# A change to a kernel

A Trainium2 kernel in raw Bass. Each change is traced through the code before it is run; then its result is given, and at the end why.

## The inputs

From the reference program:

~~~python
kernel_name = 'mk_adaln_d1_jaxref_r8_563a82'
_drawn_inputs = setup_inputs
def setup_inputs(seed: int=0):
    np.random.seed(seed)
    _w = jnp.asarray
    def _L0_attn_setup():
        import jax, jax.numpy as jnp
        import numpy as np
        D_HEAD = 64
        MASK_FILL = -1000000.0
        key = jax.random.key(seed)
        ks = jax.random.split(key, 5)
        batch, seq, d_model, n_heads, d_head = (4, 256, 128, 16, D_HEAD)
        bound_qkv = float(np.sqrt(6.0 / (d_model + n_heads * d_head)))
        bound_out = float(np.sqrt(6.0 / (d_head + n_heads * d_model)))
        return {'resid': jax.random.normal(ks[0], (batch, seq, d_model), dtype=jnp.float32), 'W_Q': jax.random.uniform(ks[1], (d_model, n_heads, d_head), jnp.float32, -bound_qkv, bound_qkv), 'W_K': jax.random.uniform(ks[2], (d_model, n_heads, d_head), jnp.float32, -bound_qkv, bound_qkv), 'W_V': jax.random.uniform(ks[3], (d_model, n_heads, d_head), jnp.float32, -bound_qkv, bound_qkv), 'W_out': jax.random.uniform(ks[4], (d_head, n_heads, d_model), jnp.float32, -bound_out, bound_out), 'b_out': jnp.zeros((d_model,), dtype=jnp.float32)}
    _L0_attn_in = _L0_attn_setup()
    def _L0_ffn_setup():
        import jax, jax.numpy as jnp
        import numpy as np
        from jax import lax
        D = 128
        H = 512
        E = 8
        TOPK = 2
        key = jax.random.key(seed)
        ks = jax.random.split(key, 7)
        s = 0.02
        return {'x': jax.random.normal(ks[0], (2, 256, D), dtype=jnp.float32), 'W1': jax.random.normal(ks[1], (E, D, H), dtype=jnp.float32) * s, 'b1': jnp.zeros((E, H), dtype=jnp.float32), 'W2': jax.random.normal(ks[2], (E, H, D), dtype=jnp.float32) * s, 'b2': jnp.zeros((E, D), dtype=jnp.float32), 'Wr': jax.random.normal(ks[3], (D, E), dtype=jnp.float32) * s, 'br': jnp.zeros((E,), dtype=jnp.float32)}
    _L0_ffn_in = _L0_ffn_setup()
    _L0_c = _w((lambda *s: np.random.randn(*s).astype(np.float32) * 0.05)(16, 128))
    _L0_wmod = _w((lambda *s: np.random.randn(*s).astype(np.float32) * 0.05)(128, 6 * 128) * 128 ** (-0.5))
    _d = {'L0_attn_resid': _L0_attn_in['resid'], 'L0_attn_W_Q': _L0_attn_in['W_Q'], 'L0_attn_W_K': _L0_attn_in['W_K'], 'L0_attn_W_V': _L0_attn_in['W_V'], 'L0_attn_W_out': _L0_attn_in['W_out'], 'L0_attn_b_out': _L0_attn_in['b_out'], 'L0_ffn_W1': _L0_ffn_in['W1'], 'L0_ffn_b1': _L0_ffn_in['b1'], 'L0_ffn_W2': _L0_ffn_in['W2'], 'L0_ffn_b2': _L0_ffn_in['b2'], 'L0_ffn_Wr': _L0_ffn_in['Wr'], 'L0_ffn_br': _L0_ffn_in['br'], 'L0_c': _L0_c, 'L0_wmod': _L0_wmod}
    _x0 = _d['L0_attn_resid']
    _d['L0_attn_resid'] = jax.random.normal(jax.random.fold_in(jax.random.key(seed), 1), (16, 512, 128), dtype=_x0.dtype)
    del _x0
    return _d
def setup_inputs(seed=0):
    import zlib
    import numpy as np
    out = dict(_drawn_inputs(seed))
    spreads = {'L0_attn_b_out': (0.0, 0.338),
     'L0_ffn_b1': (0.0, 0.8),
     'L0_ffn_b2': (0.0, 0.487),
     'L0_ffn_br': (0.0, 0.46)}
    factors = {'L0_attn_W_Q': 8.0,
     'L0_attn_W_K': 8.0,
     'L0_attn_W_V': 4.134,
     'L0_attn_W_out': 4.081,
     'L0_ffn_W1': 5.97,
     'L0_ffn_W2': 5.39,
     'L0_ffn_Wr': 3.655}
    for name, (base, spread) in spreads.items():
        noise = np.random.default_rng([zlib.crc32(name.encode()), seed]).standard_normal(out[name].shape)
        drawn = base * np.exp(spread * noise) if base else spread * noise
        out[name] = jnp.asarray(drawn.astype(out[name].dtype))
    for name, factor in factors.items():
        out[name] = (out[name] * factor).astype(out[name].dtype)
    return out
~~~

## The kernel

This version passes the check below. Parts that the changes do not touch are left out, as marked.

~~~python
from contextlib import ExitStack
import concourse.bass as bass
from concourse import mybir
F32 = mybir.dt.float32
F32R = mybir.dt.float32r
ALU = mybir.AluOpType
ACT = mybir.ActivationFunctionType
AX = mybir.AxisListType
ds = bass.ds
P = 128
EPS = 1e-5
NEG = -1e30
# ... lines 13 to 16 left out
ROW_AT = {3: 0, 2: 512, 0: 896, 1: 1024}
ROW_IN_BANK = {3: 0, 2: 0, 0: 384, 1: 0}
# ... lines 19 to 30 left out
AHEAD = [[], [2, 3], [2, 3], [2, 3], [2, 3], [2], [], [2]]
def ahead_before(e):
    return sum(len(AHEAD[i]) for i in range(e))
def adaln_moe_kernel(nc, resid, W_Q, W_K, W_V, W_out, b_out, W1, b1, W2, b2, Wr, br, c_in, wmod, out):
    B, S, D = resid.shape
    NH, DH = W_Q.shape[1], W_Q.shape[2]
    E, _, H = W1.shape
    NT = S // P
    NP = NH // 2
    HC = H // P
    QK = NH * DH
    SCALE = float(DH) ** -0.5
    assert D == P and S == 512 and DH == 64 and NP == 8 and E == 8 and HC == 4 and B >= 4
    with ExitStack() as ctx:
        def sb(name, shape, dt=F32, at=ctx):
            return at.enter_context(nc.sbuf_tensor(name, shape, dt))
        def sem(name):
            return ctx.enter_context(nc.semaphore(name))
# ... lines 49 to 53 left out
        S_BANK = [s_banks[0:2], s_banks[2:4], [spare, g_bank]]
# ... lines 55 to 72 left out
        def pair(per, b, p):
            return per * NP * b + per * p
        def wait_alone(engine, semaphore, count):
            engine.wait_ge(semaphore, count)
            engine.nop(nofuse=True)
# ... lines 78 to 82 left out
        def batches_from_middle(engine, front, rear, middle):
# ... lines 84 to 88 left out
            def onward(b, first, last):
                rear(b, middle, first, last)
                for p in range(middle + 1, NP):
# ... lines 92 to 100 left out
            upto(B - 1, False, True)
            onward(B - 1, False, True)
        def turned(u, first_bank):
            two = banks[:, first_bank:first_bank + 2, :]
            if u < 2:
                return (probs_T[:, u, 0:1024].rearrange("p (j a s) -> p j a s", a=2, s=DH),
                        two.rearrange("p a (j s) -> p j a s", s=DH))
            return (probs_T[:, :, 1024:1280].rearrange("p h (r a s) -> p h r a s", a=2, s=DH),
                    two[:, :, 0:256].rearrange("p a (h r s) -> p h r a s", h=2, s=DH))
        side = banks[:, 4:6, 256:512].rearrange("p a (t s) -> p t a s", s=DH)
        def in_halves(x):
            return x.rearrange("p (t a s) -> p t a s", a=2, s=DH)
        def before(b, p):
            return (b, p - 1) if p > 0 else (b - 1, NP - 1)
        def two_before(b, p):
            return before(*before(b, p))
        def three_before(b, p):
            return before(*two_before(b, p))
        def after(b, p):
            return (b, p + 1) if p < NP - 1 else (b + 1, 0)
        x_in = sem("x_in")
        with ExitStack() as pa:
            def sa(name, shape, dt=F32):
                return sb(name, shape, dt, pa)
            wq = [sa("wq_hi", [P, QK], F32R), sa("wq_lo", [P, QK], F32R)]
            wk = [sa("wk_hi", [P, QK], F32R), sa("wk_lo", [P, QK], F32R)]
            wv = [sa("wv_hi", [P, QK], F32R), sa("wv_lo", [P, QK], F32R)]
            q_hi2 = sa("q_hi2", [P, 2, S], F32R)
            q_lo2 = sa("q_lo2", [P, 2, S], F32R)
            k_hi2 = sa("k_hi2", [P, 2, S], F32R)
            k_lo2 = sa("k_lo2", [P, 2, S], F32R)
            wo = [sa("wo_hi", [P, NP, D], F32R), sa("wo_lo", [P, NP, D], F32R)]
            probs_T = sa("probs_T", [P, 2, HEAD_COLS])
            attn_T = sa("attn_T", [P, S])
            o_part = sa("o_part", [P, S])
            mask_w = sa("mask_w", [P, 512])
            z_hi = sa("z_hi", [P, NP, S], F32R)
            z_lo = sa("z_lo", [P, NP, S], F32R)
            v_sb = sa("v_sb", [P, NT, QK])
            probs = sa("probs", [P, 2, 2, HEAD_COLS])
        with ExitStack() as pb:
            def sbb(name, shape, dt=F32):
                return sb(name, shape, dt, pb)
            assert QK == 2 * H and H == S and H == HC * D and 2 * HEAD_COLS == 5 * H
            w1_hi = sbb("w1_hi", [P, E, H], F32R)
            w1_lo = sbb("w1_lo", [P, E, H], F32R)
            w2_hi = sbb("w2_hi", [P, E, HC, D], F32R)
            w2_lo = sbb("w2_lo", [P, E, HC, D], F32R)
            hidden = sbb("hidden", [P, 2, HC, S])
            hid_lo = sbb("hid_lo", [P, 2, HC, S], F32R)
            hid_hi = sbb("hid_hi", [P, 2, HC, S], F32R)
            w_rows = sbb("w_rows", [P, E, S])
            y_w = sbb("y_w", [P, S])
            acc = sbb("acc", [P, S])
            def sa(name, shape, dt=F32):
                return sb(name, shape, dt, pb)
            h_hi = sa("h_hi", [P, S], F32R)
            h_lo = sa("h_lo", [P, S], F32R)
            bo_col = sa("bo_col", [P, 1])
# ... lines 160 to 165 stand in the diff
            wmod_sb = zv[:, 0:6 * D]
            c_rows = zv[0:B, 1024:1024 + D]
            b1_rows = zv[0:E * HC, 1152:1152 + P]
            b2_rows = zv[0:E, 1600:1600 + D]
            c_cols = zv[:, 1280:1280 + B]
            e_c = zv[:, 1312:1312 + B]
            e1_c = zv[:, 1344:1344 + B]
            sig_c = zv[:, 1376:1376 + B]
            silu_c = zv[:, 1408:1408 + B]
            g_sign = [hidden[:, 1, 1, 0:B], hidden[:, 1, 1, 32:32 + B]]
            g_mag = [hidden[:, 1, 1, 64:64 + B], hidden[:, 1, 1, 96:96 + B]]
            flat_w = [tuple(w[:, :] for w in pair_w) for pair_w in (wq, wk, wv)]
            flat_w.append(tuple(w[:, :, :].rearrange("p n d -> p (n d)") for w in wo))
            w_raw = sa("w_raw", [P, E, H])
            logits = sa("logits", [P, NT, E])
            logits_T = sa("logits_T", [P, P])
            top = sa("top", [P, NT, E])
            chosen = sa("chosen", [P, NT, E])
            shifted = sa("shifted", [P, NT, E])
            expd = sa("expd", [P, NT, E])
            kept = sa("kept", [P, NT, E])
            w_now = sa("w_now", [P, NT, E])
            w_sum = sa("w_sum", [P, NT])
            w_rsum = sa("w_rsum", [P, NT])
            w_T = sa("w_T", [NT * E, P])
            w_kept = nc.dram_tensor("w_kept", [B, E, S], F32)
            acc_gated = sa("acc_gated", [P, S])
            y_result = sa("y_result", [P, NT, D])
# ... lines 194 to 238 left out
            exp_c = sem("exp_c")
            dve_chain = sem("dve_chain")
            c_ok = sem("c_ok")
            silu_ok = sem("silu_ok")
            mod_ok = sem("mod_ok")
            mod_ps = sem("mod_ps")
            gates_ok = sem("gates_ok")
            b_ok = sem("b_ok")
            w_split = sem("w_split")
            first_rounded = sem("first_rounded")
            first_split = sem("first_split")
            qk_ps = sem("qk_ps")
            s_ps = sem("s_ps")
            t_ps = sem("t_ps")
            z_ps = sem("z_ps")
            v_ps = sem("v_ps")
            lnT_ps = sem("lnT_ps")
            o_ps = sem("o_ps")
            oT_ps = sem("oT_ps")
            q_hi = sem("q_hi")
            k_hi = sem("k_hi")
            t_act = sem("t_act")
            p_exp = sem("p_exp")
            v_done = sem("v_done")
            h_full = sem("h_full")
            h_rounded = sem("h_rounded")
# ... lines 265 to 270 stand in the diff
            rden = sem("rden")
            z_done = sem("z_done")
            ln_stat = sem("ln_stat")
            ln_mv = sem("ln_mv")
            ln_xn = sem("ln_xn")
            h_rest = sem("h_rest")
            o_gated = sem("o_gated")
            x_mid = sem("x_mid")
            p_norm = sem("p_norm")
            ln_eps = sem("ln_eps")
            ln_rstd = sem("ln_rstd")
            with nc.Block() as block:
                @block.sync
                def _(sp):
                    def body(b, first, last):
                        if not last:
                            sp.wait_ge(x_in, 16 * b + 16)
                            sp.dma_start(x_all[:, ds((b + 1) * NT, NT), :],
                                         resid[ds(b + 1, 1)].rearrange("b (t p) d -> p (b t) d", p=P))\
                                .then_inc(x_in, 16)
                    sp.dma_start(c_rows, c_in).then_inc(load_c, 16)
                    sp.dma_start(x_all[:, 0:NT, :], resid[0].rearrange("(t p) d -> p t d", p=P)).then_inc(x_in, 16)
                    sp.dma_start(wmod_sb, wmod).then_inc(load_mod, 16)
                    for i, src in enumerate((W_Q, W_K)):
                        sp.dma_start(raw_w[i][:, 0:P], src.rearrange("d h c -> d (h c)")[:, 0:P]).then_inc(load_first[i], 16)
                    sp.dma_start(b1_rows, b1.rearrange("e (c p) -> (e c) p", p=P)).then_inc(load_b, 16)
# ... lines 297 to 338 left out
                def _(pool):
                    def inv_std(b):
                        wait_alone(pool, ln_mv, NT * b + NT)
                        pool.tensor_scalar(var_eps[:, :], meanvar[:, :, 1], EPS, 1.0, ALU.add, ALU.mult)\
# ... lines 343 to 357 left out
                    for half in range(2):
                        pool.dma_start(raw_wo[half * DH:(half + 1) * DH, :].rearrange("p (n d) -> p n d", n=NP),
                                       wo_v[half]).then_inc(load_w[3], 16)
                    pool.dma_start(bo_col[:, :], b_out.rearrange("(d o) -> d o", o=1)).then_inc(load_kept, 16)
                    pool.dma_start(br_b[:, :], br.partition_broadcast(P)).then_inc(load_kept, 16)
                    pool.dma_start(wr_sb[:, :], Wr).then_inc(load_kept, 16)
                    pool.wait_ge(load_kept, 48)
                    def router_inv_std(b):
                        wait_alone(pool, r_mv, NT * b + NT)
                        pool.tensor_scalar(var_eps[:, :], meanvar[:, :, 1], EPS, 1.0, ALU.add, ALU.mult).then_inc(r_eps, 1)
                        pool.wait_ge(r_eps, b + 1)
                        pool.tensor_tensor(rstd[:, :], var_eps[:, :], neg_half[:, :], ALU.pow).then_inc(r_rstd, 1)
                    def summed(b, e):
                        return (E - 1) * b + e
                    def add_expert(b, e):
                        wait_alone(pool, y_weighted, expert(b, e) + 1)
                        if e > 1:
                            wait_alone(pool, y_summed, summed(b, e - 1))
                        pool.tensor_tensor(acc[:, :], acc[:, :], y_w[:, :], ALU.add).then_inc(y_summed, 1)
                    def body(b, first, last):
                        for p in range(NP):
                            if p == 2 and not last:
                                inv_std(b + 1)
                            if p == 2 and last:
                                router_inv_std(0)
                            wait_alone(pool, rden, pair(1, b, p) + 1)
                            for h in range(2):
                                for r in ROW_ORDER:
                                    at, n = ROW_AT[r], (r + 1) * P
                                    part = probs[:, p % 2, h, at:at + n]
# ... lines 388 to 393 stand in the diff
                            add_expert(b - 1, E - 1)
                        if not last:
                            router_inv_std(b + 1)
                        if first:
                            pool.wait_ge(oT_ps, B)
                        for e in range(1, E - 2 if last else E - 1):
                            add_expert(b, e)
                    batches(pool, experts)
                @block.tensor
                def _(pe):
                    def split_product(ps, a, b):
                        pe.matmul(ps, a[0], b[0], start=True, stop=False)
                        pe.matmul(ps, a[1], b[0], start=False, stop=False)
                        return pe.matmul(ps, a[0], b[1], start=False, stop=True)
                    h_cols = (h_hi[:, :], h_lo[:, :])
                    def project_q(b, p):
                        pe.wait_ge(h_rest, b + 1)
                        if not isinstance(b, int) or b > 0 or p > 0:
                            pe.wait_ge(q_lo, pair(1, b, p))
                        cols = slice(p * P, (p + 1) * P)
                        split_product(q_bank, (wq[0][:, cols], wq[1][:, cols]), h_cols).then_inc(qk_ps, 1)
                    def project_k(b, p):
                        if not isinstance(b, int) or b > 0 or p > 0:
                            pe.wait_ge(k_lo, pair(1, b, p))
                        cols = slice(p * P, (p + 1) * P)
                        split_product(k_bank, (wk[0][:, cols], wk[1][:, cols]), h_cols).then_inc(qk_ps, 1)
                    def turn_beside(tiles):
                        for t, tile in enumerate(tiles):
                            for half in range(2):
                                own = slice(half * DH, (half + 1) * DH)
                                mm = pe.transpose(side[:, t, half, :], tile[own, :], ident[own, own])
                        return mm
# ... lines 426 to 431 stand in the diff
                            pe.wait_ge(k_lo, pair(1, b, p) + 1)
                        if young and not begin:
                            pe.wait_ge(s_masked, (2, 6, 8)[u])
# ... lines 435 to 440 stand in the diff
                            for q, k, start, stop in ((q_hi2, k_hi2, True, False), (q_lo2, k_hi2, False, False),
                                                      (q_hi2, k_lo2, False, True)):
                                for h in range(2):
                                    own = slice(h * DH, (h + 1) * DH)
                                    mm = pe.matmul(S_BANK[u][h][:, at:at + n], q[own, p % 2, rows],
                                                   k[own, p % 2, 0:n], start=start, stop=stop)
                        mm.then_inc(s_ps, 1)
                    T_HEAD = [(0, r) for r in range(4)] + [(1, r) for r in range(1, 4)] + [(3, 3)]
                    T_UNITS = [[(h, c, r, j * DH) for j, (c, r) in enumerate(T_HEAD)] for h in range(2)]
                    T_UNITS.append([(h, 2, r, (2 * h + r - 2) * DH) for h in range(2) for r in (2, 3)])
                    def transposes(b, p, u, first_bank):
                        for h, c, r, at in T_UNITS[u]:
                            src = ROW_AT[r] + c * P
                            for half in range(2):
                                own = slice(half * DH, (half + 1) * DH)
                                mm = pe.transpose(banks[:, first_bank + half, at:at + DH],
                                                  probs[own, p % 2, h, src:src + P], ident[own, own])
                        mm.then_inc(t_ps, 1)
                    def weigh_values(b, p, bank=z_bank):
                        pe.wait_ge(t_dve, pair(2, b, p) + 2)
                        pe.wait_ge(t_act, pair(1, b, p) + 1)
                        pe.wait_ge(v_done, 8 * b + 4 + 4 * (p // 4))
                        for c in range(NT):
                            for h in range(2):
                                n = S - c * P
                                hc = (2 * p + h) * DH
                                mm = pe.matmul(bank[h * DH:(h + 1) * DH, c * P:S], v_sb[:, c, hc:hc + DH],
                                               probs_T[:, h, KEY_AT[c]:KEY_AT[c] + n], start=(c == 0), stop=(c == NT - 1))
                        mm.then_inc(z_ps, 1)
                    def values(b, p, n, i):
# ... lines 471 to 473 left out
                        pe.wait_ge(s_masked, pair(8, b, p) + (7, 2)[n])
                        toks, cols = slice(t * P, (t + 1) * P), slice(half * 512, half * 512 + 512)
                        split_product(V_BANK[n], (h_hi[:, toks], h_lo[:, toks]),
                                      (wv[0][:, cols], wv[1][:, cols])).then_inc(v_ps, 1)
                    def project_out(b, half, masked, part=range(4), bank=o_bank):
                        pe.wait_ge(z_done, pair(1, b, 4 * half + 4))
                        pe.wait_ge(s_masked, masked)
                        for i in part:
                            p, begin, end = 4 * half + i, i == 0, i == 3
                            pe.matmul(bank, wo[0][:, p, :], z_hi[:, p, :], start=begin, stop=False)
# ... lines 484 to 522 left out
                    def first_chunk(b, e, c, begin):
                        if not begin:
                            pe.wait_ge(hid, HC * expert(b, e - 1) + c + 1)
                        cols = slice(c * P, (c + 1) * P)
# ... lines 527 to 535 left out
                    def second_layer(b, e, young):
                        y_bank = y_banks[e % 2]
                        if not young:
                            pe.wait_ge(y_weighted, expert(b, e) - 1)
                        for c in range(HC):
                            pe.wait_ge(hid_lo_ok, HC * expert(b, e) + c + 1)
                            hi, lo = hid_hi[:, e % 2, c, :], hid_lo[:, e % 2, c, :]
                            pe.matmul(y_bank, w2_hi[:, e, c, :], hi, start=(c == 0), stop=False)
                            pe.matmul(y_bank, w2_lo[:, e, c, :], hi, start=False, stop=False)
                            mm = pe.matmul(y_bank, w2_hi[:, e, c, :], lo, start=False, stop=(c == HC - 1))
                        mm.then_inc(y_ps, 1)
                    def sum_T(b):
                        pe.wait_ge(y_gated, b + 1)
                        for t in range(NT):
                            mm = pe.transpose(out_bank[:, t * P:(t + 1) * P], acc_gated[:, t * P:(t + 1) * P],
                                              ident[:, :])
                        mm.then_inc(out_ps, 1)
                    def body(b, first, last):
                        for p in range(NP):
                            begin, young = first and p == 0, first and p < 2
                            has_next = not (last and p == NP - 1)
                            prev, prev2, nxt = before(b, p), two_before(b, p), after(b, p)
                            done = pair(8, b, p)
                            now = chunks(p, first, last)
                            put = chunk_banks(p, first, last)
                            if p > 0 and 1 in chunk_banks(p - 1, first, last):
                                pe.wait_ge(v_done, 8 * b + chunks(p - 1, first, last)[-1] + 1)
                            if p == 0 and not first:
                                pe.wait_ge(v_done, 8 * b + 1)
                            if p == 3 and not first:
# ... lines 566 to 578 stand in the diff
                            scores(b, p, 2, begin, young)
                            if not young:
                                weigh_values(*prev2)
                            if begin:
                                pe.wait_ge(w_split, 1)
                            if has_next:
                                project_q(*nxt)
                            if begin:
                                pe.wait_ge(w_split, 2)
                            if has_next:
                                pe.wait_ge(s_masked, done + 1)
                                project_k(*nxt)
                            if first and p == 1:
                                pe.wait_ge(w_split, 3)
                            if first and p == 6:
                                pe.wait_ge(w_split, 4)
                            for n, i in enumerate(now):
                                if n > 1:
                                    pe.wait_ge(v_done, 8 * b + now[n - 2] + 1)
                                values(b, p, put[n], i)
                            if p == 2 and not first:
                                project_out(b - 1, 1, done + 2)
                            if p == 6 and not last:
                                project_out(b, 0, done + 2)
                            if p == 7 and last:
                                pe.wait_ge(s_masked, done + 1)
                                router_logits(0, k_bank)
                                project_out(b, 0, done + 2, range(2))
                            if not begin:
                                pe.wait_ge(s_masked, done + 6)
# ... lines 609 to 614 left out
                                wait_alone(pe, p_norm, pair(8, *prev) + 8)
# ... lines 616 to 618 left out
                                wait_alone(pe, s_masked, done + 8)
                                transposes(*prev, 0, T_PAIR[0])
                                if not young:
                                    pe.wait_ge(z_done, pair(1, *prev))
                                if has_next:
                                    pe.wait_ge(q_lo, pair(1, *nxt) + 1)
# ... lines 625 to 664 left out
                    project_out(end, 0, pair(8, end, NP), range(2, 4))
                    weigh_values(end, NP - 2, banks[:, 4, :])
# ... lines 667 to 672 left out
                    wait_alone(pe, p_norm, pair(8, end, NP))
                    transposes(end, NP - 1, 2, T_PAIR_END[2])
                    wait_alone(pe, hid, 2)
                    transposes(end, NP - 1, 0, T_PAIR_END[0])
                    wait_alone(pe, z_done, pair(1, end, NP - 1))
                    transposes(end, NP - 1, 1, T_PAIR_END[1])
                    pe.wait_ge(o_half, B)
                    first_chunk(0, 0, 3, True)
                    weigh_values(end, NP - 1, banks[:, 6, :])
# ... lines 682 to 685 left out
                    project_out(end, 1, pair(8, end, NP), bank=s_banks[3])
# ... lines 687 to 725 left out
                    for half in range(2):
                        cols = slice(half * 2 * P, (half + 1) * 2 * P)
# ... lines 728 to 743 left out
                def _(act):
# ... lines 745 to 750 left out
                    def round_q(b, p, reused):
                        act.wait_ge(qk_ps, pair(2, b, p) + 1)
                        if reused:
                            act.wait_ge(s_ps, pair(3, b, p) - 3)
                        act.activation(q_hi2[:, p % 2, :], q_bank, ACT.Copy).then_inc(q_hi, 1)
                    def round_k(b, p):
                        act.wait_ge(qk_ps, pair(2, b, p) + 2)
                        act.activation(k_hi2[:, p % 2, :], k_bank, ACT.Copy).then_inc(k_hi, 1)
                    def evac_T(b, p, begin, first_bank=T_PAIR[1]):
                        act.wait_ge(t_ps, pair(3, b, p) + T_PLACE[1])
                        if not begin:
                            act.wait_ge(z_ps, pair(1, b, p))
                        act.activation(*turned(1, first_bank), ACT.Copy).then_inc(t_act, 1)
                    def exponentials(b, p, h, u, rows=None):
                        for i, r in enumerate(UNITS[u]):
                            if rows is not None and r not in rows:
                                continue
                            at, n, col = ROW_AT[r], (r + 1) * P, 4 * h + r
                            act.wait_ge(s_masked, pair(8, b, p) + masked_at(h, u) + i + 1)
                            part = probs[:, p % 2, h, at:at + n]
                            act.activation(part, part, ACT.Exp, bias=neg_max[:, p % 2, col:col + 1], scale=-1.0,
                                           accum_out=denom[:, p % 2, col:col + 1]).then_inc(p_exp, 1)
                    def round_h(b):
                        act.wait_ge(h_full, b + 1)
                        if not isinstance(b, int) or b > 0:
                            act.wait_ge(qk_ps, pair(2, b, 0))
                        act.activation(h_hi[:, :], hf[:, :], ACT.Copy).then_inc(h_rounded, 1)
                    def round_z(b, p, bank=z_bank):
                        act.wait_ge(z_ps, pair(1, b, p) + 1)
# ... lines 780 to 786 left out
                    def values_out(b, n, i):
                        cols = slice((i // 4) % 2 * 512, (i // 4) % 2 * 512 + 512)
                        act.wait_ge(v_ps, 8 * b + i + 1)
                        act.activation(v_sb[:, i % 4, cols], V_BANK[n], ACT.Copy).then_inc(v_done, 1)
                    def round_weights(i):
                        (hi, lo), raw, load = flat_w[i], (raw_w + [raw_wo])[i], load_w[i]
                        begin = P if i < 2 else 0
                        act.wait_ge(load, 32 if i == 3 else 16)
                        act.activation(hi[:, begin:QK], raw[:, begin:QK], ACT.Copy).then_inc(w_rounded, 1)
# ... lines 796 to 825 left out
                    def router_round_h(b):
# ... lines 827 to 829 left out
                        else:
                            act.wait_ge(qk_ps, 2 * NP * B)
# ... lines 832 to 846 left out
                    def hidden_chunk(b, e, c, young):
                        act.wait_ge(hid_ps, HC * expert(b, e) + c + 1)
                        if not young:
# ... lines 850 to 852 left out
                    def round_chunk(b, e, c, young):
                        act.wait_ge(hid, HC * expert(b, e) + c + 1)
                        if not young:
                            act.wait_ge(y_ps, expert(b, e - 1))
                        act.activation(hid_hi[:, e % 2, c, :], hidden[:, e % 2, c, :], ACT.Copy).then_inc(hid_hi_act, 1)
                    def round_ahead(b, e, c, young):
                        act.wait_ge(hid, HC * expert(b, e) + c + 1)
                        if not young:
                            act.wait_ge(y_ps, expert(b, e - 1))
                        act.activation(hid_hi[:, e % 2, c, :], hidden[:, e % 2, c, :], ACT.Copy).then_inc(hid_hi_ahead, 1)
                    def front(b, p, first, last):
                        begin = first and p == 0
                        has_next = not (last and p == NP - 1)
                        prev, nxt = before(b, p), after(b, p)
                        now = chunks(p, first, last)
                        exponentials(b, p, 0, 0)
                        exponentials(b, p, 1, 0)
                        if begin:
                            round_q(*nxt, False)
                            round_k(*nxt)
                        exponentials(b, p, 0, 1)
                        exponentials(b, p, 1, 1, [2])
                        if not (first and p < 2):
                            round_z(*two_before(b, p))
                        if has_next and not begin:
                            round_q(*nxt, True)
                        exponentials(b, p, 1, 1, [0])
                        if has_next and not begin:
                            round_k(*nxt)
                        if not has_next:
                            round_w(1, 0)
                            round_w(1, 1)
                        put = chunk_banks(p, first, last)
                        if now:
                            values_out(b, put[0], now[0])
                        exponentials(b, p, 0, 2)
                    def rear(b, p, first, last):
                        begin = first and p == 0
                        prev = before(b, p)
                        now = chunks(p, first, last)
# ... lines 893 to 898 stand in the diff
                        if p == 5 and last:
                            act.wait_ge(t_dve, pair(2, *prev) + 1)
                            router_h_evac(0, in_halves(hf[:, :]), side)
                        if p == 6 and not last:
                            round_h(b + 1)
# ... lines 904 to 910 stand in the diff
                            round_weights(3)
                    batches_from_middle(act, front, rear, 2)
                    for e in range(2, 4):
                        round_w(1, e)
                    half_out(B - 1)
                    for e in range(4, 6):
                        round_w(1, e)
                    round_z(B - 1, NP - 2, banks[:, 4, :])
                    logit_exp(0)
                    hidden_chunk(0, 0, 0, True)
                    hidden_chunk(0, 0, 1, True)
                    round_w(1, 6)
                    evac_T(B - 1, NP - 1, False, T_PAIR_END[1])
                    hidden_chunk(0, 0, 2, True)
                    round_w(1, 7)
                    round_z(B - 1, NP - 1, banks[:, 6, :])
                    weights_out(0, s_banks[2])
                    round_chunk(0, 0, 0, True)
                    round_chunk(0, 0, 1, True)
                    hidden_chunk(0, 0, 3, True)
                    round_w(2, 0)
                    act.wait_ge(o_ps, 2 * B)
                    def experts(b, first, last):
                        for e in range(E):
                            young = first and e < 2
                            if first and e == 0:
                                continue
                            if first:
                                round_w(2, e)
                            hidden_chunk(b, e, 0, young)
# ... lines 941 to 944 left out
                            hidden_chunk(b, e, 1, young)
                            if e == 7 and first:
                                router_round_h(b + 1)
                            round_chunk(b, e, 0, young)
                            hidden_chunk(b, e, 2, young)
                            if e == 7 and not first and not last:
                                router_round_h(b + 1)
                            round_chunk(b, e, 1, young)
                            hidden_chunk(b, e, 3, young)
# ... lines 954 to 959 left out
                            if first:
                                for c in AHEAD[e]:
                                    round_ahead(b, e, c, young)
# ... lines 963 to 972 left out
                def _(dve):
# ... lines 974 to 992 left out
                    def rest_q(b, p):
                        dve.wait_ge(q_hi, pair(1, b, p) + 1)
                        dve.tensor_tensor(q_lo2[:, p % 2, :], q_bank, q_hi2[:, p % 2, :].bitcast(F32),
                                          ALU.subtract).then_inc(q_lo, 1)
                    def rest_k(b, p):
                        dve.wait_ge(k_hi, pair(1, b, p) + 1)
                        dve.tensor_tensor(k_lo2[:, p % 2, :], k_bank, k_hi2[:, p % 2, :].bitcast(F32),
                                          ALU.subtract).then_inc(k_lo, 1)
                    def evac_T(b, p, u, begin, first_bank):
                        dve.wait_ge(t_ps, pair(3, b, p) + T_PLACE[u])
                        if not begin:
                            dve.wait_ge(z_ps, pair(1, b, p))
                        dve.tensor_copy(*turned(u, first_bank)).then_inc(t_dve, 1)
                    def mask_and_max(b, p, h, u):
                        wait_alone(dve, s_ps, pair(3, b, p) + u + 1)
                        for r in UNITS[u]:
                            at, n, col = ROW_AT[r], (r + 1) * P, ROW_IN_BANK[r]
                            dve.tensor_tensor_reduce(out=probs[:, p % 2, h, at:at + n],
                                                     in0=S_BANK[u][h][:, col:col + n],
                                                     in1=mask_w[:, 512 - n:512], scale=-SCALE, scalar=BIG,
                                                     op0=ALU.add, op1=ALU.min,
                                                     accum_out=neg_max[:, p % 2, 4 * h + r:4 * h + r + 1])\
                                .then_inc(s_masked, 1)
                    def invert_sums(b, p):
                        dve.wait_ge(p_exp, pair(8, b, p) + 8)
                        dve.reciprocal(rdenom[:, p % 2, :], denom[:, p % 2, :]).then_inc(rden, 1)
                    def rest_z(b, p, bank=z_bank):
                        dve.wait_ge(z_rounded, pair(1, b, p) + 1)
                        dve.tensor_tensor(z_lo[:, p, :], bank, z_hi[:, p, :].bitcast(F32), ALU.subtract)\
                            .then_inc(z_done, 1)
                    def gate_attention(b, bank=o_bank):
# ... lines 1024 to 1027 left out
                        dve.scalar_tensor_tensor(out=attn_T[:, :], in0=bank, scalar=gate_cols[:, 0, ds(b, 1)],
                                                 in1=o_part[:, :], op0=ALU.mult, op1=ALU.add).then_inc(o_gated, 1)
                    def add_attention(b, bank=None):
                        dve.wait_ge(oT_ps, b + 1)
                        xs = x_all[:, ds(b * NT, NT), :]
                        if bank is None:
                            xs, turned_o = xs.rearrange("p t (a s) -> p t a s", s=DH), side
                        else:
                            turned_o = bank.rearrange("p (t d) -> p t d", t=NT)
                        dve.tensor_tensor(xs, turned_o, xs, ALU.add).then_inc(x_mid, 1)
# ... lines 1038 to 1046 left out
                    def split_weights(i):
                        (hi, lo), raw = flat_w[i], (raw_w + [raw_wo])[i]
                        begin = P if i < 2 else 0
                        dve.wait_ge(w_rounded, i + 1)
                        dve.tensor_tensor(lo[:, begin:QK], raw[:, begin:QK], hi[:, begin:QK].bitcast(F32), ALU.subtract)\
# ... lines 1052 to 1071 left out
                    link(dve.tensor_scalar(e1_c, e_c, 1.0, None, ALU.add))
# ... lines 1073 to 1078 left out
                    dve.tensor_scalar(mod_cols[:, 1, :], mod_cols[:, 1, :], 1.0, None, ALU.add).then_inc(mod_ok, 1)
# ... lines 1080 to 1084 left out
                    link(dve.tensor_scalar(mod_cols[:, 4, :], mod_cols[:, 4, :], 1.0, None, ALU.add))
# ... lines 1086 to 1119 left out
                    def choose(b, bank=logit_bank):
                        dve.wait_ge(r_logit_ps, b + 1)
                        router_link(b, dve.tensor_tensor(logits[:, :, :], bank,
                                                  br_b[:, :].unsqueeze(1).broadcast_to([P, NT, E]), ALU.add))
# ... lines 1124 to 1129 left out
                    def weights(b):
                        dve.wait_ge(r_exp, b + 1)
                        router_link(b, dve.tensor_tensor(kept[:, :, :], expd[:, :, :], chosen[:, :, :], ALU.mult))
                        router_link(b, dve.tensor_reduce(w_sum[:, :], kept[:, :, :], AX.X, ALU.add))
# ... lines 1134 to 1141 left out
                    def rest_chunk(b, e, c, young):
# ... lines 1143 to 1148 left out
                        else:
                            own_before = 2 * expert(b, e) - ahead_before(e if in_first else E)
                            own = [i for i in (2, 3) if not (in_first and i in AHEAD[e])].index(c) + 1
                            dve.wait_ge(hid, HC * expert(b, e) + c + 1)
                            if not young:
                                dve.wait_ge(y_ps, expert(b, e - 1))
                            dve.tensor_copy(hi, full).then_inc(hid_hi_dve, 1)
                            dve.wait_ge(hid_hi_dve, own_before + own)
                        dve.tensor_tensor(hid_lo[:, e % 2, c, :], full, hi.bitcast(F32), ALU.subtract)\
                            .then_inc(hid_lo_ok, 1)
                    def weigh_expert(b, e, begin):
                        dve.wait_ge(y_ps, expert(b, e) + 1)
                        dve.wait_ge(w_laid[e], 16 * (b + 1))
                        if e == 0 and not begin:
# ... lines 1163 to 1165 left out
                        dve.scalar_tensor_tensor(out=acc[:, :] if e == 0 else y_w[:, :], in0=y_banks[e % 2],
                                                 scalar=b2_cols[:, e:e + 1], in1=w_rows[:, e, :],
                                                 op0=ALU.add, op1=ALU.mult).then_inc(y_weighted, 1)
                    def finish(b, begin):
                        dve.wait_ge(out_ps, b + 1)
                        if not begin:
                            dve.wait_ge(stored, 16 * b)
                        dve.tensor_tensor(y_result[:, :, :], out_bank.rearrange("p (t d) -> p t d", t=NT),
                                          x_all[:, ds(b * NT, NT), :], ALU.add).then_inc(y_out, 1)
                    def front(b, p, first, last):
                        begin, nxt = first and p == 0, after(b, p)
                        if not begin:
# ... lines 1178 to 1181 left out
                        if begin:
# ... lines 1183 to 1187 left out
                    def rear(b, p, first, last):
                        begin, early = first and p == 0, first and p < 2
                        prev, nxt = before(b, p), after(b, p)
                        has_next = not (last and p == NP - 1)
# ... lines 1192 to 1201 left out
                        if has_next and not begin:
# ... lines 1203 to 1219 left out
                        if not begin:
# ... lines 1221 to 1223 left out
                        if not begin:
# ... lines 1225 to 1227 left out
                    invert_sums(end, NP - 1)
                    choose(0, k_bank[:, 0:NT * E].rearrange("p (t e) -> p t e", t=NT))
                    split_expert(1, 2)
                    rest_z(end, NP - 2, banks[:, 4, :])
                    split_expert(1, 3)
                    evac_T(end, NP - 1, 2, False, T_PAIR_END[2])
                    evac_T(end, NP - 1, 0, False, T_PAIR_END[0])
# ... lines 1235 to 1237 left out
                    rest_z(end, NP - 1, banks[:, 6, :])
# ... lines 1239 to 1243 left out
                    def experts(b, first, last):
                        for e in range(E):
                            young = first and e < 2
# ... lines 1247 to 1250 left out
                            for c in range(HC):
# ... lines 1252 to 1255 left out
                                if not (first and e == 0):
                                    rest_chunk(b, e, c, young)
# ... lines 1258 to 1274 left out
                    dve.scalar_tensor_tensor(out=acc_gated[:, :], in0=y_w[:, :], scalar=gate_cols[:, 1, B - 1:B],
                                             in1=acc_gated[:, :], op0=ALU.mult, op1=ALU.add).then_inc(half_gated, 1)
                    dve.wait_ge(w_laid[E - 1], 16 * B)
                    dve.wait_ge(half_gated, 1)
                    for half in range(2):
                        cols = slice(half * 2 * P, (half + 1) * 2 * P)
                        dve.wait_ge(y_ps, expert(B - 1, E - 1) + half + 1)
                        dve.scalar_tensor_tensor(out=acc[:, cols], in0=Y_LAST[half],
                                                 scalar=b2_cols[:, E - 1:E], in1=w_rows[:, E - 1, cols],
                                                 op0=ALU.add, op1=ALU.mult).then_inc(half_weighed, 1)
                        dve.wait_ge(half_weighed, half + 1)
                        dve.scalar_tensor_tensor(out=acc_gated[:, cols], in0=acc[:, cols], scalar=gate_cols[:, 1, B - 1:B],
                                                 in1=acc_gated[:, cols], op0=ALU.mult, op1=ALU.add).then_inc(half_gated, 1)
                    dve.wait_ge(stored, 16 * (B - 1))
                    for half in range(2):
                        dve.wait_ge(out_ps, B + half)
                        dve.tensor_tensor(y_result[:, 2 * half:2 * half + 2, :],
                                          banks[:, 6 + half, 0:2 * P].rearrange("p (t d) -> p t d", t=2),
                                          x_all[:, (B - 1) * NT + 2 * half:(B - 1) * NT + 2 * half + 2, :], ALU.add)\
# ... lines 1294 to 1307 left out
    shape = inputs["L0_attn_resid"].shape
# ... lines 1309 to 1312 left out
~~~

## The check

Each version is built for the chip and then run in the instruction-level simulator with its race detector on. The run must end, and the outputs must be finite and agree with the reference within bounds. A version can fail by a data race, a semaphore race, a deadlock, NaN or inf, wrong values, a read of memory that it has not written, or a refusal by the build. The simulator fills memory that was never written with NaN and refuses most reads of bytes that still belong to an earlier tile.

## Change 1, to the kernel above

~~~diff
--- before.py
+++ after.py
@@ -160,6 +160,8 @@
             neg_max = sa("neg_max", [P, 2, 8])
             denom = sa("denom", [P, 2, 8])
             rdenom = sa("rdenom", [P, 2, 8])
+            q_full = sa("q_full", [P, 2, P])
+            k_full = sa("k_full", [P, 2, P])
             raw_w = [v_sb[:, i, :] for i in range(3)]
             raw_wo = hidden[:, 1, 2:4, :].rearrange("p c s -> p (c s)")
             zv = probs[:, 1, :, :].rearrange("p b n -> p (b n)")
@@ -265,6 +267,7 @@
             o_half = sem("o_half")
             z_rounded = sem("z_rounded")
             q_lo = sem("q_lo")
+            q_whole, k_whole = sem("q_whole"), sem("k_whole")
             k_lo = sem("k_lo")
             t_dve = sem("t_dve")
             s_masked = sem("s_masked")
@@ -388,6 +391,17 @@
                                     pool.tensor_scalar(part, part, rdenom[:, p % 2, 4 * h + r:4 * h + r + 1], 1.0,
                                                        ALU.mult, ALU.mult)\
                                         .then_inc(p_norm, 1)
+                            if not (last and p >= NP - 2):
+                                join(*after(*after(b, p)))
+                    def join(b, p):
+                        wait_alone(pool, q_lo, pair(1, b, p) + 1)
+                        pool.tensor_tensor(q_full[:, p % 2, :], q_hi2[:, p % 2, 0:P].bitcast(F32),
+                                           q_lo2[:, p % 2, 0:P].bitcast(F32), ALU.add).then_inc(q_whole, 1)
+                        wait_alone(pool, k_lo, pair(1, b, p) + 1)
+                        pool.tensor_tensor(k_full[:, p % 2, :], k_hi2[:, p % 2, 0:P].bitcast(F32),
+                                           k_lo2[:, p % 2, 0:P].bitcast(F32), ALU.add).then_inc(k_whole, 1)
+                    join(0, 0)
+                    join(0, 1)
                     batches(pool, body)
                     def experts(b, first, last):
                         if not first:
@@ -426,6 +440,18 @@
                     def h_transposes(b):
                         wait_alone(pe, ln_xn, NT * b + NT)
                         turn_beside([xn[:, t, :] for t in range(NT)]).then_inc(lnT_ps, 1)
+                    def first_rows(b, p, begin, young):
+                        pe.wait_ge(q_whole, pair(1, b, p) + 1)
+                        pe.wait_ge(k_whole, pair(1, b, p) + 1)
+                        if young and not begin:
+                            pe.wait_ge(s_masked, 6)
+                        if not young:
+                            pe.wait_ge(t_dve, pair(2, b, p) - 3)
+                        at = ROW_IN_BANK[0]
+                        for h in range(2):
+                            own = slice(h * DH, (h + 1) * DH)
+                            pe.matmul(S_BANK[1][h][:, at:at + P], q_full[own, p % 2, :], k_full[own, p % 2, :],
+                                      start=True, stop=True)
                     def scores(b, p, u, begin, young):
                         if u == 0:
                             pe.wait_ge(q_lo, pair(1, b, p) + 1)
@@ -435,6 +461,8 @@
                         if not young and u > 0:
                             pe.wait_ge(t_dve, pair(2, b, p) - (3, 2)[u - 1])
                         for r in UNITS[u]:
+                            if r == 0:
+                                continue
                             n = (r + 1) * P
                             at = ROW_IN_BANK[r]
                             rows = slice(r * P, (r + 1) * P)
@@ -566,13 +594,14 @@
                                 pe.wait_ge(o_gated, b)
                             if p == 7 and not last:
                                 pe.wait_ge(o_half, b + 1)
-                            scores(b, p, 0, begin, young)
                             if p == 5 and not first:
                                 pe.wait_ge(x_mid, b)
                             if p == 6 and not last:
                                 pe.wait_ge(h_full, b + 2)
                             if p == 6 and last:
                                 pe.wait_ge(r_full, 1)
+                            first_rows(b, p, begin, young)
+                            scores(b, p, 0, begin, young)
                             scores(b, p, 1, begin, young)
                             if begin:
                                 pe.wait_ge(b_ok, 1)
@@ -893,6 +922,7 @@
                         put = chunk_banks(p, first, last)
                         for n, i in zip(put[1:], now[1:]):
                             values_out(b, n, i)
+                        exponentials(b, p, 1, 2)
                         if p == 5 and not last:
                             act.wait_ge(t_dve, pair(2, *prev) + 1)
                             h_evac(b + 1, in_halves(hf[:, :]), side)
@@ -904,7 +934,6 @@
                             half_out(b)
                         if p == 6 and last:
                             router_round_h(0)
-                        exponentials(b, p, 1, 2)
                         if not begin:
                             evac_T(*prev, first and p == 1)
                         if begin:
~~~

### Trace

1. The diff, hunk by hunk.
- Hunk 1: SBUF `q_full`, `k_full`, [P, 2, P] F32, 1024 B per partition each, inside `pb` after `rdenom`.
- Hunk 2: semaphores `q_whole`, `k_whole`.
- Hunk 3: Pool gains `join`, called for pairs 0 and 1 before the loop and for pair p+2 at each trip's end. It reads `q_hi2`, `q_lo2`, `k_hi2`, `k_lo2` columns 0:P.
- Hunk 4: PE gains `first_rows`, plain fp32 matmuls into `S_BANK[1][h]` columns 384:512.
- Hunk 5: `scores` skips r == 0.
- Hunk 6: `scores(b, p, 0)` moves below the `x_mid`, `h_full`, `r_full` waits; `first_rows` precedes it.
- Hunks 7 and 8: ACT's `exponentials(b, p, 1, 2)` moves ahead of the `h_evac`, `round_h` and `half_out` work.

2. Where do the new tensors lie, given that `pb` reuses the bytes of `pa`? In KiB, `pa` is 24 (wq, wk, wv) + 16 (q, k) + 8 (wo) + 10 (probs_T) + 6 + 32 (z) + 16 (v_sb) + 20 (probs) = 132. `pb` up to `acc` is 32 + 32 + 48 + 16 + 4 = 132. The new tensors follow that, so they overlay no attention buffer. Growth is 2 KiB; the whole total includes left-out allocations and cannot be formed.

3. Counts of `q_whole`. The pre-loop joins give 2. The trips give 8B, minus the two skipped by `last and p >= NP - 2`, so the total is 8B. Trip p = 6 joins (b+1, 0), trip 7 joins (b+1, 1), and the last batch's trip 5 joins (b, 7). Pair (b, p) is therefore increment 8b + p + 1, matching `pair(1, b, p) + 1`. Pool is the only incrementer and nothing clears the count. `join` is defined before `batches(pool, body)` calls it.

4. Are the join inputs ready? `rest_q` waits for `q_hi` and then increments `q_lo`. Pool waits for `q_lo` at pair + 1, which covers both halves; K is the same. The operands are SBUF and the F32R ones are bitcast to F32. Pool touches no PSUM, and each Q7 core reads its own partitions, with no Pool-written input.

5. Can ACT overwrite `q_hi2[p % 2]` while Pool reads it? `round_q(b, p+2, True)` waits for `s_ps` at 3(p+2) − 3 = 3p + 3, all scores of pair p. Those follow PE's `q_whole` and `k_whole` waits for pair p, so both joins have completed. `round_k` follows `round_q` and its waits on ACT, and the DVE remainders follow `q_hi` and `k_hi`. At begin, `round_q(0, 1, False)` writes slot 1 for the first time. The chain holds.

6. Can Pool overwrite `q_full[p % 2]` while PE reads it? `join(p+2)` runs after Pool waited for `rden` of pair p. That needs `p_exp` 8, hence all masks of p, hence `s_ps` of p. The matmuls of `first_rows(p)` come before those of `scores(p, …)`, and the Trainium skill (TensorE: Matmul & The Clock Gate) says matmuls complete in program order. The overwrite is ordered.

7. Late overlays: `w1_lo` lies over `q_hi2` and `q_lo2`, and `w2_hi` over `k_hi2` and `k_lo2`. Some of the writers' waits are left out. `join(end, 7)` finishes before `first_rows(end, 7)`, so any writer ordered after that pair's scores is also after the join.

8. Does `first_rows` share a bank with an open group? Units 1 are rows 2 and 0: row 2 takes columns 0:384, row 0 takes 384:512. Row 0 is now one start+stop matmul before row 2 opens. Row 2's start clears bits over the bank, but the Trainium skill (PSUM) says data stays, and row 0 never accumulates again. Its finished values survive. `mm` is still bound by row 2, so `s_ps` rises after both. Head h keeps its own bank, so different row tiles do not share one.

9. Operands: lhsT `q_full[own]` is 64 × 128, rhs `k_full[own]` 64 × 128, output 128 × 128 fp32 in PSUM. The sum hi + lo restores the projected value to fp32 rounding, and the product lacks only the omitted lo·lo error. Values should stay within bounds.

10. Is S_BANK[1] free that early? `first_rows` repeats unit 1's waits: `s_masked` 6 for pair 1, `t_dve` 2·pair − 3 later. For (0, 2) that is 1, the first DVE evacuation of pair 0. At begin there was no further wait before unit 1. Masks of pair p−1 are covered by PE's earlier wait for `done + 8` before its transposes. The `side` region's readers are released by `x_mid` (p = 5), `h_full` and `r_full` (p = 6), and `first_rows` sits after all three. The exact assignment of `s_banks` is left out, but no printed wait between old unit 0 and unit 1 is skipped.

11. Does Pool's new wait close a cycle? Before its normalisation of p+1, Pool needs `q_lo`, `k_lo` of p+2. PE projects those in trip p+1 after `scores(p+1)` and `weigh_values(p-1)`, needing norms only to p−1. PE's wait for norm p comes later, and Pool has already done it. At the start, `join(0, 0)` releases the scores of pair 0, then `project_q(0, 1)` feeds `join(0, 1)`; neither needs a norm. `inv_std(b + 1)` at p = 2 now follows `join(b, 3)`; only a DVE wait for `ln_rstd` ahead of `rest_q(b, 3)` would bite, and that order is not printed.

12. Does moving `scores(b, p, 0)` below the waits close a cycle? For `h_full` at p = 6, ACT produces it in `rear` of p = 5, before `front` of p = 6, with a `t_dve` value from pair 4. It needs no score of pair 6. For `x_mid` at p = 5, DVE's `add_attention` must come before its first mask of pair 5. Its call is in left-out lines, and no printed line shows it after that mask. The `t_dve` wait concerns transposes issued one PE trip earlier, so DVE can evacuate them before the next pair's masks.

13. The moved exponential needs mask 8 of the same pair. ACT has already waited for mask 7 through `exponentials(b, p, 0, 2)`. A cycle would need DVE to wait for `h_rounded` or similar between masks 7 and 8; nothing printed does. The order of `p_exp` increments is unchanged.

14. Weighing: data reuse, bank reuse, counts and operands close on printed lines. The riskiest new access is the early write to `S_BANK[1]`, closed by `pe.wait_ge(t_dve, pair(2, b, p) - 3)` and by the `x_mid` and `h_full` waits ahead of it. The residual risk is a deadlock through DVE's unprinted order around `x_mid` at p = 5. The forecast is a pass.

Verdict before the run: it passes the check (chance of passing: 76 in 100).

### Result

The version passed the check. It also gave the right result on a Trainium2 chip.

## Why change 1 passed

A near version failed with a data race:

~~~text
RaceCondition: Single-core race (core 0)
WRITE(probs) without proper synchronization with prior op READ(h_hi) which is PE instruction #85, but this WRITE is only synchronized with PE instructions through #77.
Prior Instruction I-975 :  PE Matmult out=[dt.float32@banks_set+512:[[4096, 128], [1, 512]]] in=[dt.float32r@h_hi_set:[[512, 128], [1, 512]], dt.float32r@wq_lo_set+256:[[1024, 128], [1, 128]]] start_tensor_calc=False stop_tensor_calc=False tile_size=(128, 128) tile_position=(0, 0) 
[cut]
~~~

From that version to this one:

~~~diff
--- before.py
+++ after.py
@@ -128,6 +128,4 @@
             q_hi2 = sa("q_hi2", [P, 2, S], F32R)
             q_lo2 = sa("q_lo2", [P, 2, S], F32R)
-            q_full = sa("q_full", [P, 2, P])
-            k_full = sa("k_full", [P, 2, P])
             k_hi2 = sa("k_hi2", [P, 2, S], F32R)
             k_lo2 = sa("k_lo2", [P, 2, S], F32R)
@@ -163,4 +161,6 @@
             denom = sa("denom", [P, 2, 8])
             rdenom = sa("rdenom", [P, 2, 8])
+            q_full = sa("q_full", [P, 2, P])
+            k_full = sa("k_full", [P, 2, P])
             raw_w = [v_sb[:, i, :] for i in range(3)]
             raw_wo = hidden[:, 1, 2:4, :].rearrange("p c s -> p (c s)")
~~~

The easiest place to break is the SBUF placement. `pa` and `pb` reuse the same bytes. Up to `probs`, `pa` holds 24 + 16 + 8 + 10 + 6 + 32 + 16 + 20 = 132 KiB per partition. `pb` up to `acc` holds 32 + 32 + 48 + 16 + 4 = 132 KiB. So `h_hi` starts exactly where `probs` ends, although both are live during attention. `q_full = sa("q_full", [P, 2, P])` and its twin, 2 KiB together, now follow `rdenom` in `pb`, past that boundary.

The near version declared them in `pa`, after `q_lo2`. Everything behind them moved up 2 KiB, and `probs` ended at 134 KiB, over all 2 KiB of `h_hi`. Its message names this pair: a write of `probs` not ordered after a PE read of `h_hi` by a matmul with `wq_lo`, part of `project_q`. The writer is not printed; it is likely the mask write into slot 1, head 1. No semaphore orders that pair, because the layout alone kept them apart. The rule comes from the code's sizes; the message confirms it.

The new data is held by `wait_alone(pool, q_lo, ...)` and its `k_lo` twin before the joins, by PE's `q_whole` and `k_whole` waits, and by `rden` before each later overwrite.

The trace in hindsight. The forecast was right. Step 2 decided it: the recount gives 132 KiB on both sides, and the new tensors lie beyond both. It did not spell out that `h_hi` would be hit if they stood in `pa`. Steps 5 and 6 close the reuse of both slots, and step 10's waits match the old unit 1. Steps 7, 10, 11 and 12 leaned on left-out lines: the writers of the late overlays, the assignment of `s_banks`, and DVE's order around `ln_rstd` and `x_mid`. The passing run, and the correct result on the chip, settle the deadlock doubts of steps 11 and 12.

To carry over. When a buffer is added to one of two SBUF scopes that reuse the same bytes, sum both scopes up to the last overlaid tensor and check which live tensor the shifted ones now reach.
